# A change to a kernel

A Trainium2 kernel in raw Bass. Each change is traced through the code before it is run; then its result is given, and at the end why.

## The inputs

From the reference program:

~~~python
kernel_name = 'mk_cond_resid_d2_seqx_r4_0dcb30'
~~~

The reference program's inputs, by name, type and shape:

~~~text
x: float32 [2, 1024, 256]
cond_1024: float32 [2, 256]
L0_cond_Wx: float32 [256, 1024]
L0_cond_Wh: float32 [256, 1024]
L0_cond_b: float32 [1024]
L1_cond_weight: float32 [256, 256]
~~~

## The kernel

This version passes the check below. Lines that stand in the diff are not repeated here, as marked.

~~~python
import concourse.bass as bass
from concourse import mybir
from contextlib import ExitStack
P = 128
EPS = 1e-8
# ... lines 6 to 41 stand in the diff
            return ctx.enter_context(nc.sbuf_tensor(name, shape, F32))
        def sem(name):
# ... lines 44 to 371 stand in the diff
~~~

## The check

Each version is built for the chip and then run in the instruction-level simulator with its race detector on. The run must end, and the outputs must be finite and agree with the reference within bounds. A version can fail by a data race, a semaphore race, a deadlock, NaN or inf, wrong values, a read of memory that it has not written, or a refusal by the build. The simulator fills memory that was never written with NaN and refuses most reads of bytes that still belong to an earlier tile.

## Change 1, to the kernel above

~~~diff
--- before.py
+++ after.py
@@ -6,36 +6,23 @@
 F32 = mybir.dt.float32
 ACT = mybir.ActivationFunctionType
 ALU = mybir.AluOpType
-def build(nc, x, cond, Wx, Wh, b, w, out):
-    B, SEQ, D = x.shape
+def build(nc, xT_in, condT_in, Wx, Wh, bT, w, outT):
+    D, B, SEQ = xT_in.shape
     K = D // P
     G = 4
-    Q = P // G
-    T = 8
-    ROWS = T * B
+    Q = 32
+    NQ = P // Q
+    F_, I_, O_, G_ = range(G)
+    SRC = (1, 0, 2, 3)
+    PAIR = 2
     SETS = 2
-    NB = 8
-    BODY = NB * T
-    R = BODY
+    BODY = SETS * PAIR
     NBODY = SEQ // BODY
-    I_, F_, O_, G_ = range(G)
-    NU, NF = 3 * B, 2 * B
-    NT = NU + NF + B
-    SEL = ([(3 * bb + 1, G_, bb) for bb in range(B)] + [(3 * bb + 2, I_, bb) for bb in range(B)]
-           + [(NU + 2 * bb + 1, F_, bb) for bb in range(B)] + [(NU + NF + bb, O_, bb) for bb in range(B)])
-    C0 = 3
-    CELL_COLS = 16
-    SCAN1_OUT = slice(C0, C0 + 2 * NU - 1, 2)
-    SCAN2_IN = slice(C0 + 1, C0 + 1 + 3 * NF - 2, 3)
-    CELL_IN = slice(C0 + 1, C0 + 1 + 6 * B - 5, 6)
-    XSTEP = 1
-    YSTEPS = list(range(2, 8))
-    YDONE = YSTEPS[-1] + 1
-    PRODUCTS = 2
-    HEAD = 64
-    PIECE = 64
-    PIECES = P // PIECE
-    HC = 2 * K
+    GB = G * B
+    CELL = 11
+    AT_C, AT_ZERO, AT_HALF = 7, 8, 10
+    NOUT = 512
+    NCH = SEQ // NOUT
     ctx = ExitStack()
     with ctx:
         def sb(name, shape):
@@ -44,328 +31,258 @@
             return ctx.enter_context(nc.semaphore(name))
         wx_sb = sb("wx_sb", [P, K, G * D])
         wh_sb = sb("wh_sb", [P, K, G * D])
-        bias_sb = sb("bias_sb", [P, G * D])
-        ones = sb("ones", [P, Q])
+        bias_sb = sb("bias_sb", [P, G, K])
+        bias_cols = sb("bias_cols", [P, K, PAIR, G, B])
         ident = sb("ident", [P, P])
-        sel = sb("sel", [P, T, NT])
-        xin = sb("xin", [P, D])
-        xT = sb("xT", [P, K, SEQ + R, B])
-        xblk = sb("xblk", [P, SETS, K, T, B])
-        hst = sb("hst", [P, SETS, K, T * (Q + B)])
-        xh = sb("xh", [P, K, B, R])
-        gates = sb("gates", [P, K, P])
-        scan1_add = sb("scan1_add", [P, NU])
-        cell = sb("cell", [P, K, CELL_COLS])
+        xh = sb("xh", [P, K, B, SEQ + BODY])
+        xr = sb("xr", [P, SETS, K, PAIR, B])
+        hst = sb("hst", [P, BODY, K, B])
+        gates = sb("gates", [P, K, B, 16])
+        junk = sb("junk", [P, K, B, G])
+        tanhc = sb("tanhc", [P, K, B])
         warmed = sb("warmed", [P, 1])
-        tanhc = sb("tanhc", [P, K, B])
         condT = sb("condT", [P, K, B])
         ysq = sb("ysq", [P, K, B])
         yscale = sb("yscale", [P, K, B])
         w_sb = sb("w_sb", [P, K, D])
         wsq = sb("wsq", [P, K, D])
-        demod = sb("demod", [P, B, D])
+        demod = sb("demod", [P, K, B])
         wmod = sb("wmod", [P, B, K, D])
-        ores = sb("ores", [P, NBODY + 1, D])
-        pA = [[ctx.enter_context(nc.psum_tensor(f"pA{s}{j}", [P, 512], F32)) for j in range(K)] for s in range(SETS)]
-        pT = [ctx.enter_context(nc.psum_tensor(f"pT{j}", [P, 512], F32)) for j in range(K)]
-        pX = [ctx.enter_context(nc.psum_tensor(f"pX{s}", [P, 512], F32)) for s in range(2)]
-        x_loaded, cond_loaded, w_loaded, wx_loaded, wh_loaded, bias_loaded, out_written = (sem(n) for n in (
-            "x_loaded", "cond_loaded", "w_loaded", "wx_loaded", "wh_loaded", "bias_loaded", "out_written"))
-        buffers_zeroed, ident_zeroed, ident_ready, operands_ready = (sem(n) for n in (
-            "buffers_zeroed", "ident_zeroed", "ident_ready", "operands_ready"))
+        ores = sb("ores", [P, 2, NOUT])
+        pS = [[ctx.enter_context(nc.psum_tensor(f"pS{s}{j}", [P, 512], F32)) for j in range(K)] for s in range(SETS)]
+        pD = ctx.enter_context(nc.psum_tensor("pD", [P, 512], F32))
+        pO = [ctx.enter_context(nc.psum_tensor(f"pO{n}", [P, 512], F32)) for n in range(2)]
+        x_begun, x_loaded, cond_loaded, w_loaded, wx_loaded, wh_loaded, bias_loaded = (sem(n) for n in (
+            "x_begun", "x_loaded", "cond_loaded", "w_loaded", "wx_loaded", "wh_loaded", "bias_loaded"))
+        out_written = [sem(f"out_written{n}") for n in range(2)]
+        ident_zeroed, ident_ready, wx_scaled, wh_scaled, bias_scaled, bias_spread, gates_zeroed, gates_set = (
+            sem(n) for n in ("ident_zeroed", "ident_ready", "wx_scaled", "wh_scaled", "bias_scaled", "bias_spread",
+                             "gates_zeroed", "gates_set"))
         ys_ready, squares_ready, demod_summed, demod_added, demod_rooted, demod_ready, wmod_ready = (sem(n) for n in (
             "ys_ready", "squares_ready", "demod_summed", "demod_added", "demod_rooted", "demod_ready", "wmod_ready"))
-        x_transposed, xT_ready, xblk_ready, block_filled = (sem(n) for n in (
-            "x_transposed", "xT_ready", "xblk_ready", "block_filled"))
-        xh_ready, result_summed, result_ready = (sem(n) for n in ("xh_ready", "result_summed", "result_ready"))
+        xr_ready, filled, xh_ready, layer_summed, result_ready = (sem(n) for n in (
+            "xr_ready", "filled", "xh_ready", "layer_summed", "result_ready"))
         sums_ready = [sem(f"sums_ready{j}") for j in range(K)]
-        sigmoids_ready = [sem(f"sigmoids_ready{j}") for j in range(K)]
-        gates_transposed = [sem(f"gates_transposed{j}") for j in range(K)]
-        u_ready = [sem(f"u_ready{j}") for j in range(K)]
+        gates_ready = [sem(f"gates_ready{j}") for j in range(K)]
         cell_ready = [sem(f"cell_ready{j}") for j in range(K)]
-        cells_kept = sem("cells_kept")
         tanh_ready = [sem(f"tanh_ready{j}") for j in range(K)]
         h_ready = [sem(f"h_ready{j}") for j in range(K)]
         block = ctx.enter_context(nc.Block())
-        def chunk(q, j):
-            return slice(q * D + j * P, q * D + (j + 1) * P)
-        def hcols(ls, j):
-            blk, t = divmod(ls, T)
-            return hst[:, blk % SETS, j, (Q + B) * t:(Q + B) * t + B]
+        XCUT = [0, 64, 384, 704, SEQ]
+        UNITS = [(b, ch, o) for ch in range(NCH) for b in range(B) for o in range(K)]
+        def wcols(g, j, c):
+            lo = SRC[g] * D + j * P + c * Q
+            return slice(lo, lo + Q)
+        def sums(st, j):
+            return pS[st][j][:, 0:PAIR * GB].rearrange("p (t g b) -> p t g b", t=PAIR, g=G)
         @block.sync
         def _(sp):
-            def load(body):
-                for bb in range(B):
-                    sp.dma_start(xin[bb * R:(bb + 1) * R, :], x[bb, bass.ds(body * R, R), :]).then_inc(x_loaded, 16)
-            def store(body):
-                for bb in range(B):
-                    sp.dma_start(out[bb, bass.ds(body * R, R), :],
-                                 ores[bb * R:(bb + 1) * R, bass.ds(body + 1, 1), :].rearrange("p o d -> p (o d)")
-                                 ).then_inc(out_written, 16)
-            load(0)
+            sp.dma_start(wx_sb[:, :, :], Wx.rearrange("(k p) g -> p k g", p=P)).then_inc(wx_loaded, 16)
+            for lo, hi in zip(XCUT, XCUT[1:]):
+                for k in range(K):
+                    sp.dma_start(xh[:, k, :, lo:hi], xT_in[k * P:(k + 1) * P, :, lo:hi]).then_inc(
+                        x_loaded if lo else x_begun, 16)
             sp.dma_start(w_sb[:, :, :], w.rearrange("(k p) o -> p k o", p=P)).then_inc(w_loaded, 16)
-            sp.dma_start(wx_sb[:, :, :], Wx.rearrange("(k p) g -> p k g", p=P)).then_inc(wx_loaded, 16)
-            for body in (1, 2):
-                sp.wait_ge(x_transposed, K * body)
-                load(body)
-            with sp.Fori(1, NBODY - 2) as it:
-                sp.wait_ge(x_transposed, it * K + 2 * K)
-                load(it + 2)
-                sp.wait_ge(result_ready, it + 1)
-                store(it - 1)
-            sp.wait_ge(x_transposed, NBODY * K)
-            load(NBODY - 1)
-            for body in range(NBODY - 3, NBODY):
-                sp.wait_ge(result_ready, body + 2)
-                store(body)
-            sp.wait_ge(out_written, 16 * B * NBODY)
+            for n, (b, ch, o) in enumerate(UNITS):
+                sp.wait_ge(result_ready, n + 1)
+                sp.dma_start(outT[o * P:(o + 1) * P, b, ch * NOUT:(ch + 1) * NOUT], ores[:, n % 2, :]).then_inc(out_written[n % 2], 16)
+            for n in range(2):
+                sp.wait_ge(out_written[n], 16 * (len(UNITS) // 2))
         @block.gpsimd
         def _(pool):
             pool.memset(ident[:, :], 0.0).then_inc(ident_zeroed, 1)
             pool.wait_ge(ident_zeroed, 1)
             pool.affine_select(out=ident[:, :], in_=ident[:, :], compare_op=ALU.not_equal, fill=1.0,
                                base=0, pattern=[[-1, P]], channel_multiplier=1).then_inc(ident_ready, 1)
-            for n in range(HC):
-                pool.memset(xh[:, n // 2, :, n % 2 * (R // 2):(n % 2 + 1) * (R // 2)], 0.0).then_inc(xh_ready, 1)
-            pool.wait_ge(xT_ready, K)
-            pool.tensor_copy(xblk[:, 0, :, :, :], xT[:, :, 0:T, :]).then_inc(xblk_ready, 1)
+            for k in range(K):
+                pool.memset(xh[:, k, :, SEQ:SEQ + BODY], 0.0).then_inc(xh_ready, 1)
+            def spread(st, t):
+                pool.tensor_copy(xr[:, st, :, :, :].rearrange("p k t b -> p k b t"), xh[:, :, :, t]).then_inc(xr_ready, 1)
+            pool.wait_ge(x_begun, 16 * K)
+            for st in range(SETS):
+                spread(st, slice(st * PAIR, (st + 1) * PAIR))
+            pool.wait_ge(x_loaded, 16 * K * (len(XCUT) - 2))
             with pool.Fori(0, NBODY) as it:
-                for n in range(NB):
-                    st = n % SETS
-                    blk = it * NB + n
-                    pool.wait_ge(block_filled, blk + 1)
-                    pool.wait_ge(xh_ready, blk * HC + HC)
-                    if n == NB - 1:
-                        pool.wait_ge(xT_ready, it * K + 2 * K)
-                    pool.tensor_copy(xblk[:, 1 - st, :, :, :],
-                                     xT[:, :, bass.ds((it * NB + (n + 1)) * T, T), :]).then_inc(xblk_ready, 1)
-                    for j in range(K):
-                        pool.wait_ge(h_ready[j], (it * NB + (n + 1)) * T + 1)
-                    if n == 0:
-                        pool.wait_ge(result_summed, it + 1)
-                    for j in range(K):
-                        diag = [hst[:, m, j, :].rearrange("p (t c) -> p t c", c=Q + B)[:, :, 0:B] for m in range(SETS)]
-                        xhj = xh[:, j, :, n * T:(n + 1) * T].rearrange("p b t -> p t b")
-                        pool.tensor_tensor(xhj[:, 0:T - 1, :], xblk[:, st, j, 0:T - 1, :],
-                                           diag[st][:, 1:T, :], ALU.add).then_inc(xh_ready, 1)
-                        pool.tensor_tensor(xhj[:, T - 1:T, :], xblk[:, st, j, T - 1:T, :],
-                                           diag[1 - st][:, 0:1, :], ALU.add).then_inc(xh_ready, 1)
+                for st in range(SETS):
+                    pool.wait_ge(filled, it * SETS + (st + 1))
+                    spread(st, bass.ds(it * BODY + (BODY + st * PAIR), PAIR))
+                    for j in range(K):
+                        pool.wait_ge(h_ready[j], it * BODY + ((st + 1) * PAIR + 1))
+                    now = xh[:, :, :, bass.ds(it * BODY + st * PAIR, PAIR)]
+                    pool.tensor_tensor(now, now, hst[:, st * PAIR:(st + 1) * PAIR, :, :].rearrange("p t k b -> p k b t"),
+                                       ALU.add).then_inc(xh_ready, 1)
         @block.scalar
         def _(act):
-            for bb in range(B):
-                act.dma_start(condT[:, :, bb], cond[bb, :].rearrange("(k p) -> p k", p=P),
-                              allow_slow_non_contiguous=True).then_inc(cond_loaded, 16)
-            act.wait_ge(buffers_zeroed, 1)
-            act.dma_start(bias_sb[0:1, :], b.rearrange("(a n) -> a n", a=1)).then_inc(bias_loaded, 16)
+            act.dma_start(bias_sb[:, :, :], bT).then_inc(bias_loaded, 16)
+            act.dma_start(condT[:, :, :], condT_in.rearrange("(k p) b -> p k b", p=P)).then_inc(cond_loaded, 16)
             act.dma_start(wh_sb[:, :, :], Wh.rearrange("(k p) g -> p k g", p=P)).then_inc(wh_loaded, 16)
             act.wait_ge(demod_added, 1)
             act.activation(demod[:, :, :], demod[:, :, :], ACT.Sqrt).then_inc(demod_rooted, 1)
-            act.activation(warmed[:, :], ones[:, 0:1], ACT.Sigmoid)
-            def result(slot):
-                act.wait_ge(result_summed, slot + 1)
-                act.activation(ores[:, bass.ds(slot, 1), :].rearrange("p o d -> p (o d)"), pX[0][:, 0:D],
-                               ACT.Copy).then_inc(result_ready, 1)
+            act.wait_ge(ident_ready, 1)
+            act.activation(warmed[:, :], ident[:, 0:1], ACT.Sigmoid)
+            act.wait_ge(gates_set, 1)
             with act.Fori(0, NBODY) as it:
-                i = it * BODY
-                for ls in range(BODY):
-                    st, t = divmod(ls, T)
-                    st %= SETS
-                    for j in range(K):
-                        act.wait_ge(sums_ready[j], i + (ls + 1))
-                        for lo in range(0, P, PIECE):
-                            act.activation(gates[:, j, lo:lo + PIECE], pA[st][j][:, lo:lo + PIECE],
-                                           ACT.Sigmoid).then_inc(sigmoids_ready[j], 1)
-                    for j in range(K):
-                        act.wait_ge(cell_ready[j], i + (ls + 1))
-                        act.activation(tanhc[:, j, :], pT[j][:, NT + 1:NT + NF:2], ACT.Tanh,
-                                       scale=2.0).then_inc(tanh_ready[j], 1)
-                    if ls == YDONE:
-                        result(it)
-            result(NBODY)
+                for s in range(BODY):
+                    st, t = divmod(s, PAIR)
+                    for j in range(K):
+                        act.wait_ge(sums_ready[j], it * BODY + (s + 1))
+                        act.activation(gates[:, j, :, 0:3 * G:3].rearrange("p b g -> p g b"), sums(st, j)[:, t, :, :],
+                                       ACT.Sigmoid).then_inc(gates_ready[j], 1)
+                    for j in range(K):
+                        act.wait_ge(cell_ready[j], it * BODY + (s + 1))
+                        act.activation(tanhc[:, j, :], gates[:, j, :, AT_C], ACT.Tanh, scale=2.0).then_inc(tanh_ready[j], 1)
         @block.tensor
         def _(pe):
-            def transposes(k):
-                pe.transpose(pX[1][:, k * P:(k + 1) * P], xin[:, k * P:(k + 1) * P], ident[:, :]).then_inc(x_transposed, 1)
-            pe.wait_ge(ident_ready, 1)
-            pe.wait_ge(x_loaded, 16 * B)
-            for k in range(K):
-                transposes(k)
+            def fill_bias(st, j):
+                for c in range(NQ):
+                    last = pe.matmul(pS[st][j][c * Q:(c + 1) * Q, 0:PAIR * GB], ident[:, c * Q:(c + 1) * Q],
+                                     bias_cols[:, j, :, :, :], start=True, stop=False, skip_group_check=True)
+                return last
+            def fill_x(st, j, k, g):
+                for c in range(NQ):
+                    last = pe.matmul(sums(st, j)[c * Q:(c + 1) * Q, :, g, :], wx_sb[:, k, wcols(g, j, c)],
+                                     xr[:, st, k, :, :], start=False, stop=False, skip_group_check=True)
+                return last
+            def rec(st, t, j, k, g, before):
+                for c in range(NQ):
+                    last = pe.matmul(sums(st, j)[c * Q:(c + 1) * Q, t, g, :], wh_sb[:, k, wcols(g, j, c)],
+                                     hst[:, before, k, :], start=False, stop=True, skip_group_check=True)
+                return last
+            XPARTS = [(j, k, g) for j in range(K) for k in range(K) for g in range(G)]
             pe.wait_ge(squares_ready, 1)
-            for bb in range(B):
-                for k in range(K):
-                    last = pe.matmul(pX[0][:, bb * D:(bb + 1) * D], ysq[:, k, bb:bb + 1].broadcast_to([P, P]), wsq[:, k, :],
+            for o in range(K):
+                for k in range(K):
+                    last = pe.matmul(pD[:, o * B:(o + 1) * B], wsq[:, k, o * P:(o + 1) * P], ysq[:, k, :],
                                      start=(k == 0), stop=(k == K - 1))
             last.then_inc(demod_summed, 1)
-            def filler(bank):
-                pe.matmul(pX[bank][0:Q, 3 * P:4 * P], ones[:, :], wh_sb[:, 0, 0:P], start=True, stop=True)
-            def fill(st, j, part):
-                for q in range(G):
-                    if part == 0:
-                        last = pe.matmul(pA[st][j][q * Q:(q + 1) * Q, 0:P], ones[:, :], bias_sb[:, chunk(q, j)],
-                                         start=True, stop=False, skip_group_check=True)
+            pe.wait_ge(ident_ready, 1)
+            pe.wait_ge(bias_spread, 1)
+            for j in range(K):
+                fill_bias(0, j)
+            pe.wait_ge(wx_scaled, 1)
+            pe.wait_ge(xr_ready, 1)
+            for j, k, g in XPARTS:
+                last = fill_x(0, j, k, g)
+            last.then_inc(filled, 1)
+            pe.wait_ge(wh_scaled, 1)
+            with pe.Fori(0, NBODY) as it:
+                for s in range(BODY):
+                    st, t = divmod(s, PAIR)
+                    before = (s - 1) % BODY
+                    pe.wait_ge(h_ready[0], it * BODY + (s + 1))
+                    for g in range(G):
+                        rec(st, t, 0, 0, g, before)
+                    for g in range(G // 2):
+                        rec(st, t, 1, 0, g, before)
+                    pe.wait_ge(h_ready[1], it * BODY + (s + 1))
+                    for g in range(G):
+                        last = rec(st, t, 0, 1, g, before)
+                    last.then_inc(sums_ready[0], 1)
+                    for g in range(G // 2, G):
+                        rec(st, t, 1, 0, g, before)
+                    for g in range(G):
+                        last = rec(st, t, 1, 1, g, before)
+                    last.then_inc(sums_ready[1], 1)
+                    other = 1 - st
+                    if t == 0:
+                        for j in range(K):
+                            fill_bias(other, j)
+                        pe.wait_ge(xr_ready, it * SETS + (st + 2))
+                        for j, k, g in XPARTS[:len(XPARTS) // 2]:
+                            fill_x(other, j, k, g)
                     else:
-                        last = pe.matmul(pA[st][j][q * Q:q * Q + ROWS, 0:P], xblk[:, st, part - 1, :, :],
-                                         wx_sb[:, part - 1, chunk(q, j)], start=False, stop=False, skip_group_check=True)
-                return last
-            FILLS = [(j, part) for j in range(K) for part in range(1 + K)]
-            def rec(st, t, j, k, lo=0, hi=P):
-                M = B * (t + 1)
-                for q in range(G):
-                    last = pe.matmul(pA[st][j][q * Q:q * Q + M, lo:hi], hst[:, st, k, Q * t:Q * t + M],
-                                     wh_sb[:, k, q * D + j * P + lo:q * D + j * P + hi],
-                                     start=False, stop=True, skip_group_check=True)
-                return last
-            pe.wait_ge(operands_ready, 4)
-            pe.wait_ge(xblk_ready, 1)
-            for j, part in FILLS:
-                last = fill(0, j, part)
-            last.then_inc(block_filled, 1)
-            for _ in range(24):
-                filler(1)
-            LAYER = ([(k, wmod, lo) for k in range(K) for lo in range(0, D, P)] + [(k, ident, k * P) for k in range(K)])
-            def layer(n):
-                k, what, lo = LAYER[n]
-                for bb in range(B):
-                    rhs = ident[:, :] if what is ident else wmod[:, bb, k, lo:lo + P]
-                    last = pe.matmul(pX[0][bb * R:(bb + 1) * R, lo:lo + P], xh[:, k, bb, :], rhs, start=(n == 0),
-                                     stop=(n == len(LAYER) - 1), skip_group_check=True)
-                if n == len(LAYER) - 1:
-                    last.then_inc(result_summed, 1)
-            with pe.Fori(0, NBODY) as it:
-                i = it * BODY
-                for ls in range(BODY):
-                    blk, t = divmod(ls, T)
-                    st = blk % SETS
-                    pe.wait_ge(h_ready[0], i + (ls + 1))
-                    rec(st, t, 0, 0)
-                    rec(st, t, 1, 0, 0, HEAD)
-                    pe.wait_ge(h_ready[1], i + (ls + 1))
-                    rec(st, t, 0, 1).then_inc(sums_ready[0], 1)
-                    rec(st, t, 1, 0, HEAD, P)
-                    pe.wait_ge(cells_kept, i + (ls + 1))
-                    rec(st, t, 1, 1).then_inc(sums_ready[1], 1)
-                    for j in range(K):
-                        for n in range(PIECES):
-                            lo = n * PIECE
-                            pe.wait_ge(sigmoids_ready[j], (i + ls) * PIECES + (n + 1))
-                            last = pe.matmul(pT[j][lo:lo + PIECE, 0:NT], gates[:, j, lo:lo + PIECE], sel[:, t, :],
-                                             start=True, stop=True)
-                        last.then_inc(gates_transposed[j], 1)
-                    work = 0
-                    n = t - (T - len(FILLS))
-                    if n >= 0:
-                        work = 1
-                        if n == 0:
-                            pe.wait_ge(xblk_ready, it * NB + (blk + 2))
-                        last = fill(1 - st, *FILLS[n])
-                        if n == len(FILLS) - 1:
-                            last.then_inc(block_filled, 1)
-                    if ls == XSTEP:
-                        pe.wait_ge(x_loaded, it * (16 * B) + 2 * 16 * B)
-                        for k in range(K):
-                            transposes(k)
-                    if ls in YSTEPS:
-                        work += 1
-                        if ls == YSTEPS[0]:
-                            pe.wait_ge(xh_ready, it * (NB * HC) + HC)
-                        layer(YSTEPS.index(ls))
-                    for _ in range(PRODUCTS - work):
-                        filler(0 if ls < YSTEPS[0] else 1)
-            pe.wait_ge(xh_ready, (NBODY * NB + 1) * HC)
-            for n in range(len(LAYER)):
-                layer(n)
+                        for j, k, g in XPARTS[len(XPARTS) // 2:]:
+                            last = fill_x(other, j, k, g)
+                        last.then_inc(filled, 1)
+            pe.wait_ge(wmod_ready, B * K)
+            pe.wait_ge(xh_ready, SETS * NBODY + K)
+            for n, (b, ch, o) in enumerate(UNITS):
+                if n >= 2:
+                    pe.wait_ge(result_ready, n - 1)
+                for k in range(K):
+                    last = pe.matmul(pO[n % 2][:, :], wmod[:, b, k, o * P:(o + 1) * P],
+                                     xh[:, k, b, ch * NOUT:(ch + 1) * NOUT], start=(k == 0), stop=(k == K - 1))
+                last.then_inc(layer_summed, 1)
         @block.vector
         def _(dve):
-            dve.memset(bias_sb[:, :], 0.0).then_inc(buffers_zeroed, 1)
-            dve.memset(ones[:, :], 1.0).then_inc(operands_ready, 1)
-            dve.memset(hst[:, :, :, :], 0.0).then_inc(buffers_zeroed, 1)
-            dve.memset(sel[:, :, :], 0.0).then_inc(buffers_zeroed, 1)
-            dve.memset(cell[:, :, :], 0.0).then_inc(buffers_zeroed, 1)
-            dve.memset(scan1_add[:, :], 0.0).then_inc(buffers_zeroed, 1)
-            dve.wait_ge(buffers_zeroed, 5)
-            dve.memset(scan1_add[:, 0:NU:3], 1.0)
-            dve.memset(scan1_add[:, 1:NU:3], -0.5)
-            dve.wait_ge(ident_ready, 1)
-            for n, q, bb in SEL:
-                dve.tensor_copy(sel[:, :, n], ident[:, q * Q + bb:q * Q + ROWS:B])
-            def untangle(k, row):
-                dve.wait_ge(x_transposed, row // R * K + K)
-                dve.tensor_copy(xT[:, k, bass.ds(row, R), :].rearrange("p t b -> p b t"),
-                                pX[1][:, k * P:(k + 1) * P].rearrange("p (b t) -> p b t", b=B)).then_inc(xT_ready, 1)
-            for k in range(K):
-                untangle(k, 0)
-            dve.wait_ge(cond_loaded, 16 * B)
+            dve.memset(gates[:, :, :, :], 0.0).then_inc(gates_zeroed, 1)
+            dve.wait_ge(gates_zeroed, 1)
+            dve.memset(gates[:, :, :, AT_HALF:AT_HALF + 1], -0.5).then_inc(gates_set, 1)
+            dve.wait_ge(bias_loaded, 16)
+            dve.tensor_scalar(bias_sb[:, G_:G_ + 1, :], bias_sb[:, G_:G_ + 1, :], 2.0, None, ALU.mult).then_inc(bias_scaled, 1)
+            dve.wait_ge(bias_scaled, 1)
+            for g in range(G):
+                for t in range(PAIR):
+                    for b in range(B):
+                        spread = dve.tensor_copy(bias_cols[:, :, t, g, b], bias_sb[:, SRC[g], :])
+            spread.then_inc(bias_spread, 1)
+            g_cols = slice(G_ * D, (G_ + 1) * D)
+            dve.wait_ge(wx_loaded, 16)
+            dve.tensor_scalar(wx_sb[:, :, g_cols], wx_sb[:, :, g_cols], 2.0, None, ALU.mult).then_inc(wx_scaled, 1)
+            dve.wait_ge(cond_loaded, 16)
             dve.tensor_scalar(yscale[:, :, :], condT[:, :, :], 1.0 / D ** 0.5, None, ALU.mult).then_inc(ys_ready, 1)
             dve.wait_ge(ys_ready, 1)
             dve.tensor_tensor(ysq[:, :, :], yscale[:, :, :], yscale[:, :, :], ALU.mult)
+            dve.wait_ge(wh_loaded, 16)
+            dve.tensor_scalar(wh_sb[:, :, g_cols], wh_sb[:, :, g_cols], 2.0, None, ALU.mult).then_inc(wh_scaled, 1)
             dve.wait_ge(w_loaded, 16)
             dve.tensor_tensor(wsq[:, :, :], w_sb[:, :, :], w_sb[:, :, :], ALU.mult).then_inc(squares_ready, 1)
-            g_cols = slice(G_ * D, (G_ + 1) * D)
-            dve.wait_ge(bias_loaded, 16)
-            dve.tensor_scalar(bias_sb[:, g_cols], bias_sb[:, g_cols], 2.0, None, ALU.mult).then_inc(operands_ready, 1)
-            dve.wait_ge(wx_loaded, 16)
-            dve.tensor_scalar(wx_sb[:, :, g_cols], wx_sb[:, :, g_cols], 2.0, None, ALU.mult).then_inc(operands_ready, 1)
-            dve.wait_ge(wh_loaded, 16)
-            dve.tensor_scalar(wh_sb[:, :, g_cols], wh_sb[:, :, g_cols], 2.0, None, ALU.mult).then_inc(operands_ready, 1)
             dve.wait_ge(demod_summed, 1)
-            dve.tensor_scalar(demod[:, :, :], pX[0][:, :].rearrange("p (b d) -> p b d", b=B), EPS, None,
+            dve.tensor_scalar(demod[:, :, :], pD[:, 0:K * B].rearrange("p (o b) -> p o b", o=K), EPS, None,
                               ALU.add).then_inc(demod_added, 1)
+            for b in range(B):
+                for k in range(K):
+                    dve.tensor_scalar(wmod[:, b, k, :], w_sb[:, k, :], yscale[:, k, b:b + 1], None,
+                                      ALU.mult).then_inc(wmod_ready, 1)
             dve.wait_ge(demod_rooted, 1)
             dve.reciprocal(demod[:, :, :], demod[:, :, :]).then_inc(demod_ready, 1)
+            for j in range(K):
+                dve.tensor_copy(hst[:, BODY - 1, j, :], condT[:, j, :]).then_inc(h_ready[j], 1)
+            with dve.Fori(0, NBODY) as it:
+                for s in range(BODY):
+                    for j in range(K):
+                        dve.wait_ge(gates_ready[j], it * BODY + (s + 1))
+                        for b in range(B):
+                            cell = dve.tensor_tensor_reduce(
+                                out=junk[:, j, b, :], in0=gates[:, j, b, 0:4:3].unsqueeze(2).broadcast_to([P, 2, 2]),
+                                in1=gates[:, j, b, AT_C:AT_C + 4].rearrange("p (a c) -> p a c", a=2),
+                                scale=1.0, scalar=0.0, op0=ALU.mult, op1=ALU.add,
+                                accum_out=gates[:, j, b, AT_C:AT_C + 1])
+                        cell.then_inc(cell_ready[j], 1)
+                    if s % PAIR == 0:
+                        dve.wait_ge(xh_ready, it * SETS + (s // PAIR + 1))
+                    for j in range(K):
+                        dve.wait_ge(tanh_ready[j], it * BODY + (s + 1))
+                        dve.tensor_tensor(hst[:, s, j, :], tanhc[:, j, :], gates[:, j, :, 6], ALU.mult).then_inc(h_ready[j], 1)
             dve.wait_ge(demod_ready, 1)
-            for bb in range(B):
-                for k in range(K):
-                    dve.scalar_tensor_tensor(out=wmod[:, bb, k, :], in0=w_sb[:, k, :], scalar=yscale[:, k, bb:bb + 1],
-                                             in1=demod[:, bb, :], op0=ALU.mult, op1=ALU.mult).then_inc(wmod_ready, 1)
-            dve.wait_ge(wmod_ready, B * K)
-            dve.memset(tanhc[:, :, :], 0.0).then_inc(cells_kept, 1)
-            for j in range(K):
-                dve.tensor_copy(hcols(0, j), condT[:, j, :]).then_inc(h_ready[j], 1)
-            with dve.Fori(0, NBODY) as it:
-                i = it * BODY
-                for ls in range(BODY):
-                    blk, t = divmod(ls, T)
-                    if t == T - 1:
-                        dve.wait_ge(xh_ready, it * (NB * HC) + (blk + 1) * HC)
-                    for step, j in (("u", 0), ("cell", 0), ("u", 1), ("h", 0), ("cell", 1), ("keep", 0), ("h", 1),
-                                    ("keep", 1)):
-                        if step == "u":
-                            dve.wait_ge(gates_transposed[j], i + (ls + 1))
-                            dve.tensor_tensor_scan(cell[:, j, SCAN1_OUT], pT[j][:, 0:NU], scan1_add[:, :], 0.0,
-                                                   ALU.mult, ALU.add).then_inc(u_ready[j], 1)
-                        elif step == "cell":
-                            dve.wait_ge(u_ready[j], i + (ls + 1))
-                            dve.tensor_tensor_scan(pT[j][:, NT:NT + NF], pT[j][:, NU:NU + NF],
-                                                   cell[:, j, SCAN2_IN], 0.0, ALU.mult, ALU.add).then_inc(cell_ready[j], 1)
-                        elif step == "keep":
-                            dve.wait_ge(cell_ready[j], i + (ls + 1))
-                            keep = dve.tensor_copy(cell[:, j, CELL_IN], pT[j][:, NT + 1:NT + NF:2])
-                            if j == K - 1:
-                                keep.then_inc(cells_kept, 1)
-                        else:
-                            dve.wait_ge(tanh_ready[j], i + (ls + 1))
-                            dve.tensor_tensor(hcols(ls + 1, j), tanhc[:, j, :], pT[j][:, NU + NF:NT],
-                                              ALU.mult).then_inc(h_ready[j], 1)
-                    if ls == XSTEP + 1:
-                        for k in range(K):
-                            untangle(k, (it + 1) * R)
-_INS = ['x', 'cond_1024', 'L0_cond_Wx', 'L0_cond_Wh', 'L0_cond_b', 'L1_cond_weight']
-_OUTS = [((2, 1024, 256), 'float32')]
+            for n, (b, ch, o) in enumerate(UNITS):
+                dve.wait_ge(layer_summed, n + 1)
+                if n >= 2:
+                    dve.wait_ge(out_written[n % 2], 16 * (n // 2))
+                dve.scalar_tensor_tensor(out=ores[:, n % 2, :], in0=pO[n % 2][:, :], scalar=demod[:, o, b:b + 1],
+                                         in1=xh[:, o, b, ch * NOUT:(ch + 1) * NOUT], op0=ALU.mult,
+                                         op1=ALU.add).then_inc(result_ready, 1)
 def kernel(**inputs):
     import numpy as _np
     import concourse.bacc as _bacc
     from concourse import mybir as _mybir
     from concourse.bass_utils import run_bass_kernel_spmd as _run
+    x = _np.asarray(inputs["x"])
+    b, seq, d = x.shape
+    laid = {
+        "xT": _np.ascontiguousarray(x.transpose(2, 0, 1)),
+        "condT": _np.ascontiguousarray(_np.asarray(inputs["cond_1024"]).T),
+        "Wx": _np.ascontiguousarray(inputs["L0_cond_Wx"]),
+        "Wh": _np.ascontiguousarray(inputs["L0_cond_Wh"]),
+        "bT": _np.ascontiguousarray(_np.asarray(inputs["L0_cond_b"]).reshape(4, d // 128, 128).transpose(2, 0, 1)),
+        "w": _np.ascontiguousarray(inputs["L1_cond_weight"]),
+    }
     nc = _bacc.Bacc("TRN2", target_bir_lowering=False, num_devices=1)
     arrays, args = {}, []
-    for name in _INS:
-        a = _np.ascontiguousarray(inputs[name])
+    for name, a in laid.items():
         arrays[f"in_{name}_dram"] = a
         args.append(nc.dram_tensor(f"in_{name}_dram", a.shape, _mybir.dt.from_np(a.dtype), kind="ExternalInput").ap())
-    for i, (shape, dtype) in enumerate(_OUTS):
-        dt = _mybir.dt.from_np(_np.dtype(dtype))
-        args.append(nc.dram_tensor(f"out_{i}_dram", shape, dt, kind="ExternalOutput").ap())
+    args.append(nc.dram_tensor("outT_dram", (d, b, seq), _mybir.dt.float32, kind="ExternalOutput").ap())
     build(nc, *args)
     r = _run(nc, [arrays], core_ids=[0])
-    got = tuple(r.results[0][f"out_{i}_dram"] for i in range(len(_OUTS)))
-    return got[0]
+    return _np.ascontiguousarray(r.results[0]["outT_dram"].transpose(1, 2, 0))
~~~

### Trace

1. The hunks, in order.
 - Constants: `D, B, SEQ = xT_in.shape` gives 256, 2, 1024. K=2, G=4, Q=32, NQ=4, PAIR=2, SETS=2, BODY=4, NBODY=256, `SRC = (1, 0, 2, 3)`, NOUT=512, NCH=2.
 - Tensors: `bias_cols`, `xr` and `junk` are new; `xh`, `hst`, `gates`, `demod` and `ores` are reshaped. PSUM holds four `pS` banks, `pD` and two `pO`.
 - Semaphores: `x_begun`, `filled`, `gates_ready`, `layer_summed`, `out_written[2]` and others.
 - Sync: x goes in four column pieces straight into `xh`; eight output units are stored at the end.
 - Pool: `spread` and one in-place residual add per pair.
 - Scalar: one strided Sigmoid per j, and Tanh from `gates` column 7.
 - Tensor: gates with channels on partitions; the layer runs after the recurrence.
 - Vector: `tensor_tensor_reduce` per batch row replaces the scans.
 - Host: inputs laid out transposed, output transposed back.

2. Space. PSUM uses 4+1+2 = 7 of 8 banks. The largest SBUF tensor is `xh`, 2·2·1028·4 = 16,448 bytes per partition; the weights take 8 KiB each for `wx_sb` and `wh_sb`. The total is far from the limit.

3. Gate order. The old code had I_=0, F_=1 in the weight columns. Now F_=0 and `SRC[0]`=1 fetch f, and I_=1 with `SRC[1]`=0 fetches i. `wcols` starts at `SRC[g] * D + j * P + c * Q`. Host `bT` is [128, 4, 2], and `bias_cols[:, :, t, g, b]` takes `bias_sb[:, SRC[g], :]`. Block 3 is doubled in bias, Wx and Wh, each copy or matmul behind `bias_scaled`, `wx_scaled` or `wh_scaled`. Order and scaling agree.

4. Cell arithmetic. Sigmoid writes columns 0:12:3, so f=0, i=3, o=6, g=9. `in0` is columns 0 and 3 repeated as f,f,i,i. `in1` is columns 7..10: c/2, 0, s(2g), -0.5. The sum is f·c/2 + i·(s(2g)-0.5), which is half the new c; Tanh has `scale=2.0`. Column 6 multiplies the tanh. Columns 7 and 8 start at zero and column 10 at -0.5, and the -0.5 memset waits `gates_zeroed`. The values are right.

5. Is the reduce legal? `out=junk[:, j, b, :]` is [P,4] while the inputs are [P,2,2]; both hold four elements. `accum_out` is column 7, which `in1` also reads. The read of column 7 is in the first element and the accumulator output leaves after the stream, so the old value is used. The Trainium skill does not say whether a builder compares shapes rather than counts; this stays a residual risk. All operands are SBUF fp32 on the same partitions, so no quadrant rule applies.

6. Vector read-after-write on column 7, which the skill's "VectorE: DVE Perf Modes" says the pipeline drain does not protect. Between cell s and cell s+1 of one j stands `dve.wait_ge(tanh_ready[j], ...)`, and that Tanh waited `cell_ready[j]`. The b=0 and b=1 reduces share no bytes; the increment is on the later one of a FIFO engine. Closed by the tanh wait.

7. PSUM accumulation. `fill_bias` uses `start=True` on each 32-partition quadrant, 16 columns. `fill_x` adds [32,2,2] in (t,b) order, matching `xr`'s (t,b). `rec` adds two columns for its t and g. Does another start clear a live group? Each quadrant gets one start per fill, before all adds to it, and the four c values are four quadrants, so no.

8. Bank conflicts. At s=0 PE fills `pS[1]` while ACT reads `pS[0]`; at s=2 it fills `pS[0]`, whose last reader was step 1. PE passed `h_ready` ≥ 3 first, and Vector runs both cells before either h, so both Sigmoids of step 1 had ended. At s=0 of the next body, `h_ready` ≥ it·4+1 covers step 3's reads of `pS[1]`. Within a step, PE writes `pS[st][1]` while ACT reads `pS[st][0]`, separate banks. Step 1's `rec` into `pS[0]` follows `h_ready` ≥ 2. No overlap remains.

9. `xr` handshake. The two initial spreads bring `xr_ready` to 2. PE waits 1 before the loop, then `it * SETS + (st + 2)`: 2 at s=0 and 3 at s=2 in body 0, 4 at s=0 of body 1. Pool adds 3 and 4 in body 0. Before overwriting set 0, Pool waits `filled` ≥ 1; before set 1, ≥ 2, which PE posts at s=1. In a middle body it=100: waits 201 and 202, posted by step 3 of body 99 and step 1 of body 100. In body 255 the spreads read columns 1024..1027, zeroed by the memsets. Is that memset ordered against Pool's own late read? Pool's `xr_ready` increments follow the memsets, PE waits on them and Pool waits `filled`; the chain closes it.

10. `hst` reuse. Initial h goes to slot 3 and `h_ready` becomes 1. PE step 0 reads slot (0-1)%4 = 3. Vector overwrites slot 3 at step 3, after `gates_ready[1]` of every earlier step. Pool's adds wait 3 and 5, meaning steps 0-1 and 2-3. Vector in body 1 waits `xh_ready` ≥ 3 before slot 0 and ≥ 4 before slot 2; two memsets plus one or two adds give exactly these. In body 255: 511 and 512, met by the adds of body 254. Every add needs h already issued, and `filled`, which PE posts before the steps whose h it adds, so no cycle arises.

11. `tanhc` and `gates` write-after-read. ACT's next Sigmoid waits `sums_ready[j]`, and even `sums_ready[0]` follows PE's wait on `h_ready[1]`, so both h products have read column 6. ACT's next Tanh waits a later `cell_ready`, after the old h on the FIFO Vector queue. Closed.

12. x loads. Pieces are 0, 64, 384, 704, 1024. `x_begun` totals 32 and is waited at 32; `x_loaded` totals 3·2·16 = 96 and is waited at 96. Only full sums are waited on, so out-of-order completion of several DMAs on one semaphore, which the skill's "DMA: Bandwidth & Descriptors" warns of, cannot satisfy a wait early. The initial spreads touch columns 0..3 only.

13. In-place add: does it spoil x before the gates use it? The columns of a pair were spread a body earlier on the same Pool queue, and PE's consumption of that spread chains back through `h_ready`. Partitions match core by core, so Pool's cross-core hazard is absent.

14. Demodulation. `pD` column pair o gets wsq^T·ysq, [128,2], two sequential groups; the second start clears only bits of finished data. Sqrt, then reciprocal behind `demod_rooted`, then `demod_ready` before use. Startup has no cycle: PE's first wait is `squares_ready`, which needs only DMAs.

15. Output. `xh_ready` ≥ 514 equals 2 + 512. Unit n waits `result_ready` ≥ n-1 for bank n%2; Vector waits `out_written[n % 2]` ≥ 16·(n//2), one semaphore per slot, n=7 giving 48. Final waits are 64 each. `pO`·demod + `xh` matches the old wmod product plus identity term. N=512 fills one bank. Host `transpose(1, 2, 0)` restores (2,1024,256).

16. Weighing. No race, count error or arithmetic error was found. The riskiest new access is the reduce reading and rewriting column 7, closed for ordering by the `tanh_ready[j]` wait; its [P,4] output against [P,2,2] inputs leaves some chance of a build refusal. The forecast is a pass.

Verdict before the run: it passes the check (chance of passing: 77 in 100).

### Result

The version passed the check.

## Why change 1 passed

A near version failed with a data race:

~~~text
RaceCondition: Single-core race (core 0)
WRITE(junk) without proper synchronization with prior op WRITE(junk) which is DVE instruction #33, but this WRITE is only synchronized with DVE instructions through #32.
Prior Instruction I-797 : DVE TENSOR_TENSOR_REDUCE wait:S[gates_ready0]>=R[DVE_tmp_794] out=[dt.float32@junk_set:[[4, 128], [1, 4]], dt.float32@gates_set+7:[[64, 128], [1, 1]]] in=[dt.float32@gates_set:[[64, 128], [3, 2], [0, 2]], dt.float32@gates_set+7:[[64, 128], [1, 4]], 0, 1] isa_opcode=174 verify=True op_name=TENSOR_TENSOR_REDUCE rd1_en=True subdim=0 shape=CustomDveShape.TTSS imm2=0.0 row=1 perf_max=0 stateful=False 
[cut]
~~~

From that version to this one (the hunks that bear on the fault; 3 others are left out):

~~~diff
--- before.py
+++ after.py
@@ -39,5 +39,5 @@
         hst = sb("hst", [P, BODY, K, B])
         gates = sb("gates", [P, K, B, 16])
-        junk = sb("junk", [P, G])
+        junk = sb("junk", [P, K, B, G])
         tanhc = sb("tanhc", [P, K, B])
         warmed = sb("warmed", [P, 1])
@@ -243,5 +245,5 @@
                         for b in range(B):
                             cell = dve.tensor_tensor_reduce(
-                                out=junk[:, :], in0=gates[:, j, b, 0:4:3].unsqueeze(2).broadcast_to([P, 2, 2]),
+                                out=junk[:, j, b, :], in0=gates[:, j, b, 0:4:3].unsqueeze(2).broadcast_to([P, 2, 2]),
                                 in1=gates[:, j, b, AT_C:AT_C + 4].rearrange("p (a c) -> p a c", a=2),
                                 scale=1.0, scalar=0.0, op0=ALU.mult, op1=ALU.add,
~~~

The easiest place to break was the discarded elementwise output of `dve.tensor_tensor_reduce`. No instruction reads `junk`, yet each of the four reduces in a step writes it, and nothing waits between b=0 and b=1 of one j. The near version declared `junk = sb("junk", [P, G])` and wrote `out=junk[:, :]` every time.

The message names WRITE(junk) after WRITE(junk): the prior write is DVE instruction #33, while the later one is synchronized only through #32. The prior instruction waits `gates_ready0` and reads `gates_set` at offset 0, so it is j=0, b=0. The later one is cut; likely it is j=0, b=1, which follows with no wait.

The rule comes from the message: program order on the Vector queue does not count as ordering for two writes of the same bytes. The skill's VectorE page speaks of a same-engine read after write.

This version has `junk = sb("junk", [P, K, B, G])` and `out=junk[:, j, b, :]`, so the four writes are disjoint. A slice is rewritten one step later, behind `dve.wait_ge(tanh_ready[j], it * BODY + (s + 1))`. That Tanh waited `cell_ready[j]`, posted by the b=1 reduce. The same chain covers column 7. The detector accepted it.

On a chip. No chip run of this version is shown, and a pass in the simulator leaves that open.

The trace in hindsight. Step 6 decided it: "The b=0 and b=1 reduces share no bytes", plus the `tanh_ready[j]` wait between steps. That is true here because `junk` has a slice per j and b, but the step never names `junk`; step 5 looks only at its shape. The near version's risk was therefore closed by a general phrase rather than shown.

Step 14 is false where it says of `squares_ready` "which needs only DMAs". A Vector multiply posts it, after waits that include `gates_zeroed`, `bias_scaled` and `ys_ready`; Vector posts those itself, so there is still no cycle. The counts recomputed hold: `filled` 201 and 202, `xh_ready` 514, `x_loaded` 96.

The result settles step 5's doubt: [P,4] output with [P,2,2] inputs builds.

To carry over. When several Vector instructions in a row write a scratch output that nobody reads, check that each has its own bytes or that a semaphore chain or an explicit drain lies between two writes of the same bytes, since the race detector counts those writes too.
